# Feed-forward 3x3 convolution: moving operand read as one contiguous run over padded rows, with wider PSUM output, padded split tiles and a strided Gelu read

A Trainium2 kernel in raw Bass, reviewed for correctness before it was run.

## The reference

~~~python
import numpy as np
import jax
import jax.numpy as jnp
def _softmax(x, axis=-1):
    return jax.nn.softmax(x, axis=axis)
def _gelu(x):
    return jax.nn.gelu(x, approximate=True)
def _silu(x):
    return jax.nn.silu(x)
def _sigmoid(x):
    return jax.nn.sigmoid(x)
def _layernorm(x, axis=-1, eps=1e-05):
    m = jnp.mean(x, axis=axis, keepdims=True)
    v = jnp.var(x, axis=axis, keepdims=True)
    return (x - m) / jnp.sqrt(v + eps)
def _scatter_add(tgt, idx, src, axis=0):
    return tgt.at[idx].add(src)
def _segment_sum(src, seg, n):
    return jax.ops.segment_sum(src, seg, n)
kernel_name = 'mk_conv_seq_d2_conv_nhwc192_r4_908793'
def setup_inputs(seed: int=0):
    np.random.seed(seed)
    _w = jnp.asarray
    def _rec_inputs():
        import jax
        import jax.numpy as jnp
        _gk = jax.random.key(seed)
        x = -0.000357 + 1 * jax.random.normal(jax.random.fold_in(_gk, 1), (32, 56, 56, 48), jnp.float32)
        return x
    x = _rec_inputs()
    def _L0_conv_setup():
        import jax, jax.numpy as jnp
        import numpy as np
        from jax import lax
        def quick_gelu(x):
            return x * jax.nn.sigmoid(1.702 * x)
        key = jax.random.key(seed)
        ks = jax.random.split(key, 12)
        B, H, W, C, D, M = (32, 56, 56, 48, 16, 8)
        g = lambda k, shape, s: jax.random.normal(k, shape, jnp.float32) * s
        return {'x': jax.random.normal(ks[0], (B, H, W, C), jnp.float32), 'W1': g(ks[1], (16, C), 0.05), 'b1': jnp.zeros((16,), jnp.float32), 'W2': g(ks[2], (16, 16), 0.05), 'b2': jnp.zeros((16,), jnp.float32), 'mask_token': g(ks[3], (M, 16), 0.05), 'Wh': g(ks[4], (D * D * 9, 16), 0.02), 'bh': g(ks[5], (D * D * 9,), 0.02), 'Wd': g(ks[6], (D, C), 0.05), 'bd': jnp.zeros((D,), jnp.float32), 'Wu': g(ks[7], (C, D), 0.02), 'bu': jnp.zeros((C,), jnp.float32)}
    _L0_conv_all = _L0_conv_setup()
    _L0_conv_in = {k: v for k, v in _L0_conv_all.items() if k in ('W1', 'b1', 'W2', 'b2', 'mask_token', 'Wh', 'bh', 'Wd', 'bd', 'Wu', 'bu')}
    del _L0_conv_all
    def _L1_conv_setup():
        import jax, jax.numpy as jnp
        import numpy as np
        B, H, W, C = (32, 56, 56, 48)
        WS, SHIFT, HEADS = (7, 3, 6)
        HEAD_DIM = C // HEADS
        SCALE = 0.17677669529663687
        HIDDEN = 4 * C
        N = WS * WS
        EPS = 0.001
        def _rel_index(ws):
            coords = np.stack(np.meshgrid(np.arange(ws), np.arange(ws), indexing='ij')).reshape(2, -1)
            rel = (coords[:, :, None] - coords[:, None, :]).transpose(1, 2, 0)
            rel[:, :, 0] += ws - 1
            rel[:, :, 1] += ws - 1
            rel[:, :, 0] *= 2 * ws - 1
            return rel.sum(-1)
        def _attn_mask(h, w, ws, ss):
            img = np.zeros((h, w), np.float32)
            cnt = 0
            for hs in (slice(0, -ws), slice(-ws, -ss), slice(-ss, None)):
                for wsl in (slice(0, -ws), slice(-ws, -ss), slice(-ss, None)):
                    img[hs, wsl] = cnt
                    cnt += 1
            win = img.reshape(h // ws, ws, w // ws, ws).transpose(0, 2, 1, 3).reshape(-1, ws * ws)
            diff = win[:, None, :] - win[:, :, None]
            return np.where(diff != 0, -100.0, 0.0).astype(np.float32)
        REL_IDX = jnp.asarray(_rel_index(WS).reshape(-1))
        ATTN_MASK = jnp.asarray(_attn_mask(H, W, WS, SHIFT))
        NW = ATTN_MASK.shape[0]
        def _window_partition(x, ws):
            b, h, w, c = x.shape
            x = x.reshape(b, h // ws, ws, w // ws, ws, c).transpose(0, 1, 3, 2, 4, 5)
            return x.reshape(-1, ws, ws, c)
        def _window_reverse(x, ws, h, w):
            c = x.shape[-1]
            x = x.reshape(-1, h // ws, w // ws, ws, ws, c).transpose(0, 1, 3, 2, 4, 5)
            return x.reshape(-1, h, w, c)
        def _layer_norm(x, g, b):
            mu = jnp.mean(x, axis=-1, keepdims=True)
            var = jnp.var(x, axis=-1, keepdims=True)
            return (x - mu) * jax.lax.rsqrt(var + EPS) * g + b
        def _forward(x, ln1_g, ln1_b, w_qkv, b_qkv, bias_table, w_proj, b_proj, ln2_g, ln2_b, w_ffn1, bn1_scale, bn1_shift, w_ffn2, bn2_scale, bn2_shift):
            shortcut = x
            h = _layer_norm(x, ln1_g, ln1_b)
            h = jnp.roll(h, (-SHIFT, -SHIFT), axis=(1, 2))
            xw = _window_partition(h, WS).reshape(-1, N, C)
            qkv = xw @ w_qkv + b_qkv
            qkv = qkv.reshape(-1, N, 3, HEADS, HEAD_DIM).transpose(2, 0, 3, 1, 4)
            q, k, v = (qkv[0] * SCALE, qkv[1], qkv[2])
            attn = jnp.einsum('whnd,whmd->whnm', q, k)
            rel_bias = bias_table[REL_IDX].reshape(N, N, HEADS).transpose(2, 0, 1)
            attn = attn + rel_bias[None]
            attn = attn.reshape(-1, NW, HEADS, N, N) + ATTN_MASK[None, :, None]
            attn = jax.nn.softmax(attn.reshape(-1, HEADS, N, N), axis=-1)
            o = jnp.einsum('whnm,whmd->whnd', attn, v)
            o = o.transpose(0, 2, 1, 3).reshape(-1, N, C)
            o = o @ w_proj + b_proj
            o = _window_reverse(o.reshape(-1, WS, WS, C), WS, H, W)
            o = jnp.roll(o, (SHIFT, SHIFT), axis=(1, 2))
            x = shortcut + o
            y = _layer_norm(x, ln2_g, ln2_b)
            dn = ('NHWC', 'HWIO', 'NHWC')
            y = jax.lax.conv_general_dilated(y, w_ffn1, (1, 1), 'SAME', dimension_numbers=dn)
            y = y * bn1_scale + bn1_shift
            y = jax.nn.gelu(y, approximate=False)
            y = jax.lax.conv_general_dilated(y, w_ffn2, (1, 1), 'SAME', dimension_numbers=dn)
            y = y * bn2_scale + bn2_shift
            return x + y
        key = jax.random.key(seed)
        ks = jax.random.split(key, 8)
        s = lambda n: 0.02
        return {'x': jax.random.normal(ks[0], (B, H, W, C), jnp.float32), 'ln1_g': jnp.ones((C,), jnp.float32), 'ln1_b': jnp.zeros((C,), jnp.float32), 'w_qkv': jax.random.normal(ks[1], (C, 3 * C), jnp.float32) * C ** (-0.5), 'b_qkv': jnp.zeros((3 * C,), jnp.float32), 'bias_table': jax.random.truncated_normal(ks[2], -2.0, 2.0, ((2 * WS - 1) ** 2, HEADS), jnp.float32) * 0.02, 'w_proj': jax.random.normal(ks[3], (C, C), jnp.float32) * C ** (-0.5), 'b_proj': jnp.zeros((C,), jnp.float32), 'ln2_g': jnp.ones((C,), jnp.float32), 'ln2_b': jnp.zeros((C,), jnp.float32), 'w_ffn1': jax.random.normal(ks[4], (3, 3, C, HIDDEN), jnp.float32) * (9 * C) ** (-0.5), 'bn1_scale': jnp.ones((HIDDEN,), jnp.float32), 'bn1_shift': jnp.zeros((HIDDEN,), jnp.float32), 'w_ffn2': jax.random.normal(ks[5], (1, 1, HIDDEN, C), jnp.float32) * HIDDEN ** (-0.5), 'bn2_scale': jnp.ones((C,), jnp.float32), 'bn2_shift': jnp.zeros((C,), jnp.float32)}
    _L1_conv_all = _L1_conv_setup()
    _L1_conv_in = {k: v for k, v in _L1_conv_all.items() if k in ('ln1_g', 'ln1_b', 'w_qkv', 'b_qkv', 'bias_table', 'w_proj', 'b_proj', 'ln2_g', 'ln2_b', 'w_ffn1', 'bn1_scale', 'bn1_shift', 'w_ffn2', 'bn2_scale', 'bn2_shift')}
    del _L1_conv_all
    return {'x': x, 'L0_conv_W1': _L0_conv_in['W1'], 'L0_conv_b1': _L0_conv_in['b1'], 'L0_conv_W2': _L0_conv_in['W2'], 'L0_conv_b2': _L0_conv_in['b2'], 'L0_conv_mask_token': _L0_conv_in['mask_token'], 'L0_conv_Wh': _L0_conv_in['Wh'], 'L0_conv_bh': _L0_conv_in['bh'], 'L0_conv_Wd': _L0_conv_in['Wd'], 'L0_conv_bd': _L0_conv_in['bd'], 'L0_conv_Wu': _L0_conv_in['Wu'], 'L0_conv_bu': _L0_conv_in['bu'], 'L1_conv_ln1_g': _L1_conv_in['ln1_g'], 'L1_conv_ln1_b': _L1_conv_in['ln1_b'], 'L1_conv_w_qkv': _L1_conv_in['w_qkv'], 'L1_conv_b_qkv': _L1_conv_in['b_qkv'], 'L1_conv_bias_table': _L1_conv_in['bias_table'], 'L1_conv_w_proj': _L1_conv_in['w_proj'], 'L1_conv_b_proj': _L1_conv_in['b_proj'], 'L1_conv_ln2_g': _L1_conv_in['ln2_g'], 'L1_conv_ln2_b': _L1_conv_in['ln2_b'], 'L1_conv_w_ffn1': _L1_conv_in['w_ffn1'], 'L1_conv_bn1_scale': _L1_conv_in['bn1_scale'], 'L1_conv_bn1_shift': _L1_conv_in['bn1_shift'], 'L1_conv_w_ffn2': _L1_conv_in['w_ffn2'], 'L1_conv_bn2_scale': _L1_conv_in['bn2_scale'], 'L1_conv_bn2_shift': _L1_conv_in['bn2_shift']}
def reference(x, L0_conv_W1, L0_conv_b1, L0_conv_W2, L0_conv_b2, L0_conv_mask_token, L0_conv_Wh, L0_conv_bh, L0_conv_Wd, L0_conv_bd, L0_conv_Wu, L0_conv_bu, L1_conv_ln1_g, L1_conv_ln1_b, L1_conv_w_qkv, L1_conv_b_qkv, L1_conv_bias_table, L1_conv_w_proj, L1_conv_b_proj, L1_conv_ln2_g, L1_conv_ln2_b, L1_conv_w_ffn1, L1_conv_bn1_scale, L1_conv_bn1_shift, L1_conv_w_ffn2, L1_conv_bn2_scale, L1_conv_bn2_shift):
    import jax
    import jax.numpy as jnp
    def _L0_conv_ref(x, W1, b1, W2, b2, mask_token, Wh, bh, Wd, bd, Wu, bu):
        import jax, jax.numpy as jnp
        import numpy as np
        from jax import lax
        def quick_gelu(x):
            return x * jax.nn.sigmoid(1.702 * x)
        B, H, W_, C = x.shape
        D = Wd.shape[0]
        M = mask_token.shape[0]
        pf = jax.nn.relu(jnp.einsum('bhwc,kc->bhwk', x, W1) + b1)
        pf = jnp.einsum('bhwk,jk->bhwj', pf, W2) + b2
        mask = jnp.einsum('bhwk,mk->mbhw', pf, mask_token)
        mask = jax.nn.softmax(mask.reshape(M, B, -1), axis=-1).reshape(M, B, H, W_)
        mwf = (mask.sum(0)[..., None] * pf).sum(axis=(1, 2))
        conv_w = (jnp.einsum('bk,ok->bo', mwf, Wh) + bh).reshape(B, D, D, 3, 3)
        xd = jnp.einsum('bhwc,dc->bhwd', x, Wd) + bd
        xp = quick_gelu(xd.transpose(0, 3, 1, 2))
        def conv1(xi, wi):
            return lax.conv_general_dilated(xi[None], wi, (1, 1), [(1, 1), (1, 1)])[0]
        xc = jax.vmap(conv1)(xp, conv_w)
        xd2 = quick_gelu(xc.transpose(0, 2, 3, 1))
        xu = jnp.einsum('bhwd,cd->bhwc', xd2, Wu) + bu
        return xu + x
    def _L1_conv_ref(x, ln1_g, ln1_b, w_qkv, b_qkv, bias_table, w_proj, b_proj, ln2_g, ln2_b, w_ffn1, bn1_scale, bn1_shift, w_ffn2, bn2_scale, bn2_shift):
        import jax, jax.numpy as jnp
        import numpy as np
        B, H, W, C = (32, 56, 56, 48)
        WS, SHIFT, HEADS = (7, 3, 6)
        HEAD_DIM = C // HEADS
        SCALE = 0.17677669529663687
        HIDDEN = 4 * C
        N = WS * WS
        EPS = 0.001
        def _rel_index(ws):
            coords = np.stack(np.meshgrid(np.arange(ws), np.arange(ws), indexing='ij')).reshape(2, -1)
            rel = (coords[:, :, None] - coords[:, None, :]).transpose(1, 2, 0)
            rel[:, :, 0] += ws - 1
            rel[:, :, 1] += ws - 1
            rel[:, :, 0] *= 2 * ws - 1
            return rel.sum(-1)
        def _attn_mask(h, w, ws, ss):
            img = np.zeros((h, w), np.float32)
            cnt = 0
            for hs in (slice(0, -ws), slice(-ws, -ss), slice(-ss, None)):
                for wsl in (slice(0, -ws), slice(-ws, -ss), slice(-ss, None)):
                    img[hs, wsl] = cnt
                    cnt += 1
            win = img.reshape(h // ws, ws, w // ws, ws).transpose(0, 2, 1, 3).reshape(-1, ws * ws)
            diff = win[:, None, :] - win[:, :, None]
            return np.where(diff != 0, -100.0, 0.0).astype(np.float32)
        REL_IDX = jnp.asarray(_rel_index(WS).reshape(-1))
        ATTN_MASK = jnp.asarray(_attn_mask(H, W, WS, SHIFT))
        NW = ATTN_MASK.shape[0]
        def _window_partition(x, ws):
            b, h, w, c = x.shape
            x = x.reshape(b, h // ws, ws, w // ws, ws, c).transpose(0, 1, 3, 2, 4, 5)
            return x.reshape(-1, ws, ws, c)
        def _window_reverse(x, ws, h, w):
            c = x.shape[-1]
            x = x.reshape(-1, h // ws, w // ws, ws, ws, c).transpose(0, 1, 3, 2, 4, 5)
            return x.reshape(-1, h, w, c)
        def _layer_norm(x, g, b):
            mu = jnp.mean(x, axis=-1, keepdims=True)
            var = jnp.var(x, axis=-1, keepdims=True)
            return (x - mu) * jax.lax.rsqrt(var + EPS) * g + b
        def _forward(x, ln1_g, ln1_b, w_qkv, b_qkv, bias_table, w_proj, b_proj, ln2_g, ln2_b, w_ffn1, bn1_scale, bn1_shift, w_ffn2, bn2_scale, bn2_shift):
            shortcut = x
            h = _layer_norm(x, ln1_g, ln1_b)
            h = jnp.roll(h, (-SHIFT, -SHIFT), axis=(1, 2))
            xw = _window_partition(h, WS).reshape(-1, N, C)
            qkv = xw @ w_qkv + b_qkv
            qkv = qkv.reshape(-1, N, 3, HEADS, HEAD_DIM).transpose(2, 0, 3, 1, 4)
            q, k, v = (qkv[0] * SCALE, qkv[1], qkv[2])
            attn = jnp.einsum('whnd,whmd->whnm', q, k)
            rel_bias = bias_table[REL_IDX].reshape(N, N, HEADS).transpose(2, 0, 1)
            attn = attn + rel_bias[None]
            attn = attn.reshape(-1, NW, HEADS, N, N) + ATTN_MASK[None, :, None]
            attn = jax.nn.softmax(attn.reshape(-1, HEADS, N, N), axis=-1)
            o = jnp.einsum('whnm,whmd->whnd', attn, v)
            o = o.transpose(0, 2, 1, 3).reshape(-1, N, C)
            o = o @ w_proj + b_proj
            o = _window_reverse(o.reshape(-1, WS, WS, C), WS, H, W)
            o = jnp.roll(o, (SHIFT, SHIFT), axis=(1, 2))
            x = shortcut + o
            y = _layer_norm(x, ln2_g, ln2_b)
            dn = ('NHWC', 'HWIO', 'NHWC')
            y = jax.lax.conv_general_dilated(y, w_ffn1, (1, 1), 'SAME', dimension_numbers=dn)
            y = y * bn1_scale + bn1_shift
            y = jax.nn.gelu(y, approximate=False)
            y = jax.lax.conv_general_dilated(y, w_ffn2, (1, 1), 'SAME', dimension_numbers=dn)
            y = y * bn2_scale + bn2_shift
            return x + y
        return _forward(x, ln1_g, ln1_b, w_qkv, b_qkv, bias_table, w_proj, b_proj, ln2_g, ln2_b, w_ffn1, bn1_scale, bn1_shift, w_ffn2, bn2_scale, bn2_shift)
    def _gn(v, G=32, eps=1e-05):
        B_, H_, W_, C_ = v.shape
        g = v.reshape(B_, H_, W_, G, C_ // G)
        m = jnp.mean(g, axis=(1, 2, 4), keepdims=True)
        s = jnp.var(g, axis=(1, 2, 4), keepdims=True)
        return ((g - m) / jnp.sqrt(s + eps)).reshape(v.shape)
    def _ln_c(v, eps=1e-06):
        m = jnp.mean(v, axis=-1, keepdims=True)
        s = jnp.var(v, axis=-1, keepdims=True)
        return (v - m) / jnp.sqrt(s + eps)
    def _ln_t(v, eps=1e-05):
        m = jnp.mean(v, axis=-1, keepdims=True)
        s = jnp.var(v, axis=-1, keepdims=True)
        return (v - m) / jnp.sqrt(s + eps)
    def _to_tokens(v):
        B_, H_, W_, C_ = v.shape
        return v.reshape(B_, H_ * W_, C_)
    def _from_tokens(t, like):
        return t.reshape(like.shape)
    x = _L0_conv_ref(x, L0_conv_W1, L0_conv_b1, L0_conv_W2, L0_conv_b2, L0_conv_mask_token, L0_conv_Wh, L0_conv_bh, L0_conv_Wd, L0_conv_bd, L0_conv_Wu, L0_conv_bu)
    x = _L1_conv_ref(x, L1_conv_ln1_g, L1_conv_ln1_b, L1_conv_w_qkv, L1_conv_b_qkv, L1_conv_bias_table, L1_conv_w_proj, L1_conv_b_proj, L1_conv_ln2_g, L1_conv_ln2_b, L1_conv_w_ffn1, L1_conv_bn1_scale, L1_conv_bn1_shift, L1_conv_w_ffn2, L1_conv_bn2_scale, L1_conv_bn2_shift)
    return x
_drawn_inputs = setup_inputs
def setup_inputs(seed=0):
    import zlib
    import numpy as np
    out = dict(_drawn_inputs(seed))
    spreads = {'L0_conv_b1': (0.0, 0.8),
     'L0_conv_b2': (0.0, 0.8),
     'L0_conv_bd': (0.0, 0.8),
     'L0_conv_bu': (0.0, 2.0),
     'L1_conv_ln1_g': (1.0, 0.6),
     'L1_conv_ln1_b': (0.0, 0.8),
     'L1_conv_b_qkv': (0.0, 0.8),
     'L1_conv_b_proj': (0.0, 2.0),
     'L1_conv_ln2_g': (1.0, 0.6),
     'L1_conv_ln2_b': (0.0, 0.8),
     'L1_conv_bn1_scale': (1.0, 0.6),
     'L1_conv_bn1_shift': (0.0, 2.0),
     'L1_conv_bn2_scale': (1.0, 0.6),
     'L1_conv_bn2_shift': (0.0, 2.0)}
    factors = {'L0_conv_W1': 8.0,
     'L0_conv_W2': 8.0,
     'L0_conv_mask_token': 8.0,
     'L0_conv_Wh': 7.467,
     'L0_conv_bh': 32.769,
     'L0_conv_Wd': 8.0,
     'L0_conv_Wu': 7.821,
     'L1_conv_bias_table': 64.0,
     'L1_conv_w_qkv': 8.0,
     'L1_conv_w_proj': 8.0,
     'L1_conv_w_ffn1': 8.0,
     'L1_conv_w_ffn2': 8.0}
    for name, (base, spread) in spreads.items():
        noise = np.random.default_rng([zlib.crc32(name.encode()), seed]).standard_normal(out[name].shape)
        drawn = base * np.exp(spread * noise) if base else spread * noise
        out[name] = jnp.asarray(drawn.astype(out[name].dtype))
    for name, factor in factors.items():
        out[name] = (out[name] * factor).astype(out[name].dtype)
    return out
~~~

## The kernel before

This version passed the check below.

Parts that the change does not touch are left out, as marked.

~~~python
from contextlib import ExitStack
import numpy as np
import concourse.bass as bass
from concourse import mybir
F32 = mybir.dt.float32
F32R = mybir.dt.float32r
ALU = mybir.AluOpType
ACT = mybir.ActivationFunctionType
AX = mybir.AxisListType
B, H, W, C = 32, 56, 56, 48
D, M = 16, 8
WS, SHIFT, HEADS = 7, 3, 6
HD = C // HEADS
HID = 4 * C
N = WS * WS
NWC = W // WS
HW = H * W
SCALE = 0.17677669529663687
EPS = 1e-3
TAPS = 9
GI = 128 // D
PAIRS = GI // 2
GROUPS = B // GI
P1 = 2 * C
R1 = 8
T1 = R1 * W
C1 = H // R1
FIRST = 2
STORES = 5
BO = 64
PP = BO + C
T2 = WS * W
RC = H // WS
CHUNKS = RC * B // 2
OP = BO + C + HEADS
HN = HEADS * N
DUOS = NWC // 2
YW = W + 2
TY = WS * YW
XP = W + SHIFT
class Pack:
    def __init__(self, shapes):
        self.place, self.width = {}, 0
        for name, (rows, cols) in shapes.items():
            self.place[name] = (rows, self.width, cols)
            self.width += cols
    def at(self, tile, name):
        rows, start, cols = self.place[name]
        return tile[0:rows, start:start + cols]
    def filled(self, arrays):
        out = np.zeros((128, self.width), np.float32)
        for name, (rows, start, cols) in self.place.items():
            out[0:rows, start:start + cols] = arrays[name].reshape(rows, cols)
        return out
PACK1 = Pack({
    "w1d": (P1, 4 * D), "w2": (128, 128), "mt": (128, GI * M),
    "wh": (128, 2 * TAPS * D), "bh": (D, TAPS * D), "wu": (128, PAIRS * P1),
    "b1": (128, 1), "b2": (128, 1), "bd": (128, 1), "bu": (P1, 1),
    "same_image": (GI * M, 128), "same_k": (128, 128), "image": (128, GI), "ci": (128, 2 * D),
    "spread_ci": (D, 128),
})
PACK2 = Pack({
    "wq": (PP, PP), "wk": (PP, PP), "wv": (PP, 2 * C), "wvd": (PP, PP), "wp": (PP, PP),
    "g1": (PP, 1), "be1": (PP, 1), "bq": (PP, 1), "bk": (PP, 1), "bv": (PP, 1), "bp": (PP, 1),
    "g2": (PP, 1), "be2": (PP, 1), "rel": (2 * N, HN), "masked": (2 * N, 4 * N),
    "center": (PP, PP), "sum": (PP, PP), "head": (PP, HEADS), "eps": (PP, 1),
    "couple": (2 * N, 2), "vones": (2 * N, HEADS // 2 * HEADS), "den": (OP, PP),
    "ident": (2 * N, 2 * N),
})
PACK3 = Pack({
    "wa": (128, 3 * HID), "wb": (PP, HID), "wf2": (HID // 2, 2 * C),
    "s1": (HID // 2, 2), "t1": (HID // 2, 2), "s2": (C, 1), "t2": (C, 1),
})
def layer0(nc, x, pack, x1s):
    ctx = ExitStack()
    with ctx:
        def sb(name, shape, dtype=F32):
            return ctx.enter_context(nc.sbuf_tensor(name, shape, dtype))
        def sem(name):
            return ctx.enter_context(nc.semaphore(name))
        cw = sb("cw1", [128, PACK1.width])
        xt = [sb(f"xt{k}", [P1, PAIRS, HW]) for k in range(2)]
        hidden = sb("hidden", [128, 2, T1])
        feat = sb("feat", [128, HW])
        mask = sb("mask", [GI * M, HW])
        mid = sb("mid", [128, 2, T1])
        down_hi = sb("down_hi", [128, H + 2, W + 2], F32R)
        down_lo = sb("down_lo", [128, H + 2, W + 2], F32R)
        conv_hi, conv_lo = sb("conv_hi", [128, 2, T1], F32R), sb("conv_lo", [128, 2, T1], F32R)
        cw_hi, cw_lo = sb("cw_hi", [128, TAPS, D], F32R), sb("cw_lo", [128, TAPS, D], F32R)
        cwt_hi = sb("cwt_hi", [128, TAPS, GI, D], F32R)
# ... lines 92 to 103 left out
        ps = [ctx.enter_context(nc.psum_tensor(f"pa{i}", [128, 512], F32)) for i in range(8)]
# ... lines 105 to 119 left out
        def w(name):
            return PACK1.at(cw, name)
        wh = w("wh").rearrange("c (s n) -> c s n", s=2)
        ci = w("ci").rearrange("c (s n) -> c s n", s=2)
        def cols(c):
            return slice(c * T1, (c + 1) * T1)
        block = ctx.enter_context(nc.Block())
        @block.sync
        def _(sp):
            sp.dma_start(cw[:, :], pack).then_inc(weights_in, 16)
            def load(k, g):
                for part, signal in ((slice(0, FIRST * T1), x_in[k]), (slice(FIRST * T1, HW), x_rest_in[k])):
                    for p in range(PAIRS):
                        sp.dma_start(xt[k][:, p, part], x[bass.ds((g * PAIRS + p) * P1, P1), part]).then_inc(signal, 16)
# ... lines 134 to 157 left out
        def _(pool):
# ... lines 159 to 161 left out
            with pool.Fori(0, GROUPS) as g:
                for c in range(C1):
                    inner = (slice(None), slice(1 + c * R1, 1 + (c + 1) * R1), slice(1, 1 + W))
                    pool.wait_ge(down_hi_set, g * C1 + c + 1)
                    pool.tensor_tensor(down_lo[inner], mid[:, c % 2, :].rearrange("q (r n) -> q r n", r=R1), down_hi[inner],
                                       ALU.subtract).then_inc(down_split, 1)
                for c in range(C1):
# ... lines 169 to 172 left out
        def _(pe):
            pe.wait_ge(weights_in, 16)
            pe.wait_ge(wu_set, 1)
            with pe.Fori(0, GROUPS // 2) as gg:
                for k in range(2):
                    g = gg * 2 + k
                    pe.wait_ge(x_in[k], gg * (PAIRS * 16) + PAIRS * 16)
                    for c in range(C1 + 2):
                        if c == FIRST:
                            pe.wait_ge(x_rest_in[k], gg * (PAIRS * 16) + PAIRS * 16)
                        if c < C1:
                            if c == 1:
                                pe.wait_ge(x1_done, g * (C1 * PAIRS) + 1)
                            for p in range(PAIRS):
                                if c >= 2 and p % 2 == 0:
                                    pe.wait_ge(relu_done, (g * C1 + c - 2) * 2 + p // 2 + 1)
                                mm = pe.matmul(ps[2 * (c % 2) + p // 2][64 * (p % 2):64 * (p % 2) + 64, 0:T1],
                                               w("w1d"), xt[k][:, p, cols(c)], start=True, stop=True)
                                if p % 2 == 1:
                                    mm.then_inc(in_mm, 1)
                        if 1 <= c <= C1:
                            pe.wait_ge(relu_done, (g * C1 + c) * 2)
                            if c >= 3:
                                pe.wait_ge(feat_done, g * C1 + c - 2)
                            pe.matmul(ps[4 + (c - 1) % 2][:, 0:T1], w("w2"), hidden[:, (c - 1) % 2, :],
                                      start=True, stop=True).then_inc(w2_done, 1)
                        if c >= 2:
                            pe.wait_ge(feat_done, g * C1 + c - 1)
                            if c >= 4:
                                pe.wait_ge(logit_done, g * C1 + c - 3)
                            pe.matmul(ps[6 + c % 2][0:GI * M, 0:T1], w("mt"), feat[:, cols(c - 2)],
                                      start=True, stop=True).then_inc(mt_done, 1)
                    pe.wait_ge(msel_done, g + 1)
                    for c in range(C1):
                        if c >= 2:
                            pe.wait_ge(part_done, g * C1 + c - 1)
                        pe.matmul(ps[6 + c % 2][:, 0:T1], msel[:, :], mask[:, cols(c)],
                                  start=True, stop=True).then_inc(msum_done, 1)
                    pe.wait_ge(mdiag_done, g + 1)
                    pe.matmul(ps[4][:, 0:GI], w("same_k"), mdiag[:, :], start=True, stop=True).then_inc(rep_done, 1)
                    pe.wait_ge(mrep_done, 2 * g + 2)
                    for s in range(2):
                        pe.matmul(ps[5][:, 0:TAPS * D], mrep[:, s, :, :].rearrange("q i c -> q (i c)"), wh[:, s, :],
                                  start=s == 0, stop=False)
                    pe.matmul(ps[5][:, 0:TAPS * D], w("spread_ci"), w("bh"), start=False, stop=True).then_inc(cw_done, 1)
                    pe.wait_ge(cwt_hi_set, g + 1)
                    pe.wait_ge(down_split, g * C1 + C1)
                    for c in range(C1 + 1):
                        if c < C1:
                            if c >= 2:
                                pe.wait_ge(gelu_done, g * C1 + c - 1)
                            for i, (weights, image) in enumerate(((cwt_hi, down_hi), (cwt_hi, down_lo), (cwt_lo, down_hi))):
                                if c == 0 and i == 2:
                                    pe.wait_ge(cwt_set, g + 1)
                                for t in range(TAPS):
                                    mm = pe.matmul(ps[c % 2][:, 0:T1], weights[:, t, :, :].rearrange("q i c -> q (i c)"),
                                                   image[:, c * R1 + t // 3:c * R1 + t // 3 + R1, t % 3:t % 3 + W],
                                                   start=i == 0 and t == 0, stop=i == 2 and t == TAPS - 1)
                            mm.then_inc(conv_done, 1)
                        if c >= 1:
                            pe.wait_ge(conv_split, g * C1 + c)
                            for p in range(PAIRS):
                                if c >= 2:
                                    pe.wait_ge(x1_done, (g * C1 + c - 2) * PAIRS + p + 2)
                                rows = slice(p * P1, (p + 1) * P1)
                                for i, (weights, image) in enumerate(((wu_hi, conv_hi), (wu_lo, conv_hi), (wu_hi, conv_lo))):
                                    mm = pe.matmul(ps[2 + p][0:P1, 0:T1], weights[:, rows], image[:, (c - 1) % 2, :],
                                                   start=i == 0, stop=i == 2)
                                mm.then_inc(up_done, 1)
        @block.scalar
        def _(act):
            act.wait_ge(weights_in, 16)
            act.wait_ge(pad_zero, 1)
            with act.Fori(0, GROUPS // 2) as gg:
                for k in range(2):
                    g = gg * 2 + k
                    for c in range(C1 + 1):
                        if c < C1:
                            if c >= 2:
                                act.wait_ge(down_split, g * C1 + c - 1)
                            for q in range(2):
                                act.wait_ge(in_mm, (g * C1 + c) * 2 + q + 1)
                                for i in range(2):
                                    rows = slice(64 * q + 32 * i, 64 * q + 32 * i + 32)
                                    ins = act.activation(mid[rows, c % 2, :], ps[2 * (c % 2) + q][64 * i + 32:64 * i + 64, 0:T1],
                                                         ACT.Gelu_apprx_sigmoid, bias=w("bd")[rows, :])
                                ins.then_inc(down_done, 1)
                            act.wait_ge(down_done, (g * C1 + c) * 2 + 2)
                            act.activation(down_hi[:, 1 + c * R1:1 + (c + 1) * R1, 1:1 + W],
                                           mid[:, c % 2, :].rearrange("q (r n) -> q r n", r=R1), ACT.Copy).then_inc(down_hi_set, 1)
                        if c >= 1:
                            act.wait_ge(w2_done, g * C1 + c)
                            act.activation(feat[:, cols(c - 1)], ps[4 + (c - 1) % 2][:, 0:T1], ACT.Identity,
                                           bias=w("b2")).then_inc(feat_done, 1)
                    act.wait_ge(nmax_done, g + 1)
                    act.activation(mask[:, :], mask[:, :], ACT.Exp, bias=nmax[:, :],
                                   accum_out=lsum[:, :]).then_inc(exp_done, 1)
                    for c in range(C1):
                        act.wait_ge(conv_done, g * C1 + c + 1)
                        if c >= 2:
                            act.wait_ge(up_done, (g * C1 + c - 1) * PAIRS)
                        act.activation(mid[:, c % 2, :], ps[c % 2][:, 0:T1], ACT.Gelu_apprx_sigmoid).then_inc(gelu_done, 1)
                        act.wait_ge(gelu_done, g * C1 + c + 1)
                        act.activation(conv_hi[:, c % 2, :], mid[:, c % 2, :], ACT.Copy).then_inc(conv_hi_set, 1)
# ... lines 277 to 345 left out
def attention(nc, x1s, pack, x2s, ys):
    ctx = ExitStack()
    with ctx:
        def sb(name, shape, dtype=F32):
            return ctx.enter_context(nc.sbuf_tensor(name, shape, dtype))
        def sem(name):
            return ctx.enter_context(nc.semaphore(name))
# ... lines 353 to 380 left out
        ps_s = [ctx.enter_context(nc.psum_tensor(f"ps_s{i}", [128, 512], F32)) for i in range(3)]
        ps_t = ctx.enter_context(nc.psum_tensor("ps_t", [128, 2, 512], F32))
        ps_o = ctx.enter_context(nc.psum_tensor("ps_o", [128, 512], F32))
        ps_m = [ctx.enter_context(nc.psum_tensor(f"ps_m{i}", [128, 512], F32)) for i in range(2)]
# ... lines 385 to 534 left out
        def _(pe):
# ... lines 536 to 564 left out
            def values(n, d, a):
# ... lines 566 to 577 left out
                mm.then_inc(pv_mm, 1)
            def misc(bank, lhs, rhs, signal):
                pe.matmul(ps_m[bank][0:PP, 0:T2], lhs, rhs, start=True, stop=True).then_inc(signal, 1)
            def sum_squares(bank, hi, lo, signal):
                pe.matmul(ps_m[bank][0:PP, 0:T2], sum_r[:, :], hi[:, :], start=True, stop=False)
                pe.matmul(ps_m[bank][0:PP, 0:T2], sum_r[:, :], lo[:, :], start=False, stop=True).then_inc(signal, 1)
            def center(n, a):
                pe.wait_ge(wrapped, n + 1)
# ... lines 586 to 592 left out
            def keys(n):
                misc(0, wks[:, :], h[:, :, 0, :], k_mm)
            def value_rows(n, half):
                if half == 0:
                    pe.wait_ge(h_twice, n + 1)
# ... lines 598 to 686 left out
        def _(act):
# ... lines 688 to 706 left out
            def queries(n, a):
# ... lines 708 to 710 left out
                for i in range(2):
                    rows = slice(BO * i, BO * i + C)
                    act.activation(qbd[a][rows, :, i * N:(i + 1) * N], ps_m[1][rows, 0:T2].rearrange("c (w k) -> c w k", w=NWC),
                                   ACT.Identity, bias=bqs[rows, :]).then_inc(q_set, 1)
            def keys(n):
                act.wait_ge(k_mm, n + 1)
                if at_edges(n)[1]:
                    act.wait_ge(kex_set, n * NWC)
                act.activation(ks[:, :, :], ps_m[0][0:PP, 0:T2].rearrange("c (w k) -> c w k", w=NWC),
                               ACT.Identity, bias=bks[:, :]).then_inc(k_set, 1)
            def outputs(n, half, a):
                act.wait_ge(pv_mm, n * DUOS + 2 * half + 2)
                for i, rows in enumerate((slice(0, BO), slice(BO, OP))):
                    ins = act.activation(
                        osb[a][rows, :, half * 4 * WS:(half + 1) * 4 * WS].rearrange("c r (w k) -> c w r k", w=4),
                        ps_o[rows, 0:4 * OP].rearrange("c (w n) -> c w n", w=4)[:, :, i * N:(i + 1) * N].rearrange(
                            "c w (r k) -> c w r k", r=WS), ACT.Copy)
                ins.then_inc(o_set, 1)
# ... lines 729 to 823 left out
        def _(dve):
# ... lines 825 to 882 left out
            def residual_in(n, a):
# ... lines 884 to 886 left out
                dve.tensor_scalar(xres[a][:, :, :], xin[a][:, :, SHIFT:XP], bps[:, 0:1], None, op0=ALU.add).then_inc(xres_set, 1)
            def value_rows(n, half, a):
                dve.wait_ge(v_mm, n * 2 + half + 1)
                if half == 0 and at_edges(n)[0]:
                    dve.wait_ge(pv_mm, n * DUOS - DUOS)
                rows = ps_m[1 - half][0:2 * N, 0:4 * 2 * C].rearrange("q (w i c) -> q w i c", w=4, i=2)
                to = vex[a][:, half * 4:half * 4 + 4, :, :]
                for head in range(HEADS):
                    own = slice(head * HD, (head + 1) * HD)
                    ins = dve.tensor_scalar(
                        to[:, :, head // 2, 0:2 * BO].rearrange("q w (i c) -> q w i c", i=2)[:, :, :, own],
                        rows[:, :, :, own], w("couple")[:, head % 2:head % 2 + 1], None, op0=ALU.mult)
                ins.then_inc(v_set, 1)
            def y_affine(n, a):
# ... lines 901 to 910 left out
                add_tables(n, 2, low)
                shift(n, 2)
                if before2:
                    y_affine(n - 2, a)
                add_tables(n, 3, low)
                if after:
                    value_rows(n + 1, 0, 1 - a)
                shift(n, 3)
                if after:
                    value_rows(n + 1, 1, 1 - a)
                if before:
                    residual(n - 1, m - 1 + a, 1 - a)
                if after:
                    residual_in(n + 1, 1 - a)
            normalize(0)
            residual_in(0, 0)
            dve.wait_ge(vones_set, 1)
            value_rows(0, 0, 0)
            value_rows(0, 1, 0)
            body.engine = dve
            each_chunk(body)
            n = CHUNKS - 1
            y_affine(n - 1, 0)
            residual(n, CHUNKS // 2 - 1, 1)
            y_affine(n, 1)
def feed_forward(nc, x2s, ys, pack, out):
    ctx = ExitStack()
    with ctx:
        def sb(name, shape, dtype=F32):
            return ctx.enter_context(nc.sbuf_tensor(name, shape, dtype))
        def sem(name):
            return ctx.enter_context(nc.semaphore(name))
        half = HID // 2
        rest = 128 - 2 * C
        slots = 4
        first_rows = 2 * R1
        cw = sb("cw3", [128, PACK3.width])
        wa_hi, wa_lo = sb("wa_hi", [128, 3 * HID], F32R), sb("wa_lo", [128, 3 * HID], F32R)
        wb_hi, wb_lo = sb("wb_hi", [PP, HID], F32R), sb("wb_lo", [PP, HID], F32R)
        wf_hi, wf_lo = sb("wf_hi", [half, 2 * C], F32R), sb("wf_lo", [half, 2 * C], F32R)
        ya = sb("ya", [128, H * YW])
        yb = sb("yb", [BO, H * YW])
        ya_hi = [sb(f"ya_hi{a}", [128, H * YW], F32R) for a in range(2)]
        ya_lo = [sb(f"ya_lo{a}", [128, H * YW], F32R) for a in range(2)]
        yb_sp = [sb(f"yb_sp{a}", [PP, H * YW], F32R) for a in range(2)]
        xr = [sb(f"xr{a}", [C, HW]) for a in range(2)]
        hid = sb("hid", [half, slots, T1])
        hid_hi, hid_lo = sb("hid_hi", [half, slots, T1], F32R), sb("hid_lo", [half, slots, T1], F32R)
        ps_h = [ctx.enter_context(nc.psum_tensor(f"ps_h{i}", [128, 512], F32)) for i in range(slots)]
        ps_f = [ctx.enter_context(nc.psum_tensor(f"ps_f{i}", [128, 512], F32)) for i in range(2)]
        weights_in, ya_zeroed, yb_zeroed = sem("ff_weights_in"), sem("ya_zeroed"), sem("yb_zeroed")
        w_hi_set, w_lo_set = sem("w_hi_set"), sem("w_lo_set")
        ya_in, yb_in = sem("ya_in"), sem("yb_in")
        x2_in = [sem(f"x2_in{a}") for a in range(2)]
        out_done = [sem(f"out_done{a}") for a in range(2)]
        ya_hi_set, yb_hi_set, y_lo_set = sem("ya_hi_set"), sem("yb_hi_set"), sem("y_lo_set")
        first_hi_set, first_lo_set = sem("first_hi_set"), sem("first_lo_set")
        h_mm, gelu_done, f_mm, shift_added, result = sem("h_mm"), sem("ff_gelu_done"), sem("f_mm"), sem("shift_added"), sem("result")
        hid_hi_set, hid_lo_set = sem("hid_hi_set"), sem("hid_lo_set")
        Y_DMAS, X_DMAS = 9, 3
        def w(name):
            return PACK3.at(cw, name)
        def by_column(tile):
            return tile[:, :].rearrange("q (k m) -> q k m", k=3)
        block = ctx.enter_context(nc.Block())
        @block.sync
        def _(sp):
            sp.dma_start(cw[:, :], pack).then_inc(weights_in, 16)
            def load_rows(pair, a, tile, first, channels, shift, move, signal):
                count = channels.stop - channels.start
                src = ys[:, pair, a * C + channels.start:a * C + channels.stop, :]
                mid = (RC - 1) * WS
                to = (SHIFT + 1 - shift) * YW - move
                sp.dma_start(tile[first:first + count, to:to + mid * YW].rearrange("c (n t) -> c n t", n=RC - 1),
                             src[0:RC - 1, :, :].rearrange("n c t -> c n t")).then_inc(signal, 16)
                low = H - SHIFT - mid - (1 if shift == 0 else 0)
                to += mid * YW
                sp.dma_start(tile[first:first + count, to:to + low * YW], src[RC - 1, :, 0:low * YW]).then_inc(signal, 16)
                skip = 1 if shift == 2 else 0
                start = (H - SHIFT - mid + skip) * YW + move
                size = (SHIFT - skip) * YW - move
                to = (skip + 1 - shift) * YW
                sp.dma_start(tile[first:first + count, to:to + size], src[RC - 1, :, start:start + size]).then_inc(signal, 16)
            def load_ya(pair, a):
                load_rows(pair, a, ya, 0, slice(0, C), 0, 0, ya_in)
                load_rows(pair, a, ya, C, slice(0, C), 1, 0, ya_in)
                load_rows(pair, a, ya, 2 * C, slice(0, rest), 2, 0, ya_in)
            def load_yb(pair, a):
                for kw in range(3):
                    load_rows(pair, a, yb, kw * (C - rest), slice(rest, C), 2, kw, yb_in)
            def load_x(pair, a):
                src = x2s[:, pair, a * C:(a + 1) * C, :]
                mid, edge = (RC - 1) * T2, SHIFT * W
                sp.dma_start(xr[a][:, edge:edge + mid].rearrange("c (n t) -> c n t", n=RC - 1),
                             src[0:RC - 1, :, :].rearrange("n c t -> c n t")).then_inc(x2_in[a], 16)
                sp.dma_start(xr[a][:, edge + mid:HW], src[RC - 1, :, 0:T2 - edge]).then_inc(x2_in[a], 16)
                sp.dma_start(xr[a][:, 0:edge], src[RC - 1, :, T2 - edge:T2]).then_inc(x2_in[a], 16)
            sp.wait_ge(ya_zeroed, 1)
            load_ya(0, 0)
            sp.wait_ge(yb_zeroed, 1)
            load_yb(0, 0)
            load_x(0, 0)
            load_x(0, 1)
            sp.wait_ge(y_lo_set, 2)
            load_ya(0, 1)
            load_yb(0, 1)
            with sp.Fori(0, B // 2 - 1) as m:
                for a in range(2):
                    image = m * 2 + a
                    sp.wait_ge(y_lo_set, image * 2 + 4)
                    load_ya(m + 1, a)
                    load_yb(m + 1, a)
                    sp.wait_ge(result, image * C1 + C1)
                    sp.dma_start(out[image, :, :], xr[a][:, :]).then_inc(out_done[a], 16)
                    sp.wait_ge(out_done[a], m * 16 + 16)
                    load_x(m + 1, a)
            for a in range(2):
                sp.wait_ge(result, (B - 2 + a) * C1 + C1)
                sp.dma_start(out[B - 2 + a, :, :], xr[a][:, :]).then_inc(out_done[a], 16)
            for a in range(2):
                sp.wait_ge(out_done[a], B // 2 * 16)
        @block.gpsimd
        def _(pool):
            for row in (0, H - 1):
                ins = pool.memset(ya[:, row * YW:(row + 1) * YW], 0.0)
            ins.then_inc(ya_zeroed, 1)
            def images(m):
                for U in range(4 * C1):
                    pool.wait_ge(hid_hi_set, m * (4 * C1) + U + 1)
                    pool.tensor_tensor(hid_lo[:, U % slots, :], hid[:, U % slots, :], hid_hi[:, U % slots, :],
                                       ALU.subtract).then_inc(hid_lo_set, 1)
            with pool.Fori(0, B // 2) as m:
                images(m)
        @block.tensor
        def _(pe):
            def convolve(bank, a, c, k):
                rows = slice(c * R1, (c + 1) * R1)
                hidden = slice(k * half, (k + 1) * half)
                def pixels(tile, kw):
                    return tile.rearrange("q (r n) -> q r n", r=H)[:, rows, kw:kw + W]
                for kw in range(3):
                    for i, (weights, image) in enumerate(((wa_hi, ya_hi), (wa_hi, ya_lo), (wa_lo, ya_hi))):
                        pe.matmul(ps_h[bank][0:half, 0:T1], by_column(weights)[:, kw, hidden],
                                  pixels(image[a][:, :], kw), start=kw == 0 and i == 0, stop=False)
                pe.matmul(ps_h[bank][0:half, 0:T1], wb_hi[:, hidden], pixels(yb_sp[a][:, :], 0), start=False, stop=False)
                pe.matmul(ps_h[bank][0:half, 0:T1], wb_lo[:, hidden], pixels(yb_sp[a][:, :], 0),
                          start=False, stop=True).then_inc(h_mm, 1)
            def feed_back(t, T):
                pe.wait_ge(hid_lo_set, 2 * t + 2)
                if not isinstance(t, int) or t >= 2:
                    pe.wait_ge(result, t - 1)
                for k in range(2):
                    slot, m = (2 * T + k) % slots, slice(k * C, (k + 1) * C)
                    for i, (weights, hidden) in enumerate(((wf_hi, hid_hi), (wf_lo, hid_hi), (wf_hi, hid_lo))):
                        mm = pe.matmul(ps_f[T % 2][0:C, 0:T1], weights[:, m], hidden[:, slot, :],
                                       start=k == 0 and i == 0, stop=k == 1 and i == 2)
                mm.then_inc(f_mm, 1)
            def images(m):
                for a in range(2):
                    start = isinstance(m, int) and a == 0
                    if start:
                        pe.wait_ge(first_lo_set, 2)
                    else:
                        pe.wait_ge(y_lo_set, m * 4 + a * 2 + 2)
                    for c in range(C1):
                        if start and c == first_rows // R1:
                            pe.wait_ge(y_lo_set, 2)
                        T = a * C1 + c
                        t = m * (2 * C1) + T
                        for k in range(2):
                            if not isinstance(m, int) or t * 2 + k >= slots:
                                pe.wait_ge(gelu_done, t * 2 + k - slots + 1)
                            convolve((2 * T + k) % slots, a, c, k)
                        if not isinstance(m, int) or t >= 1:
                            feed_back(t - 1, (T - 1) % (2 * C1))
            pe.wait_ge(w_lo_set, 3)
            images(0)
            with pe.Fori(1, B // 2) as m:
                images(m)
            feed_back(B * C1 - 1, 2 * C1 - 1)
        @block.scalar
        def _(act):
            def images(m):
                for U in range(4 * C1):
                    u = m * (4 * C1) + U
                    act.wait_ge(h_mm, u + 1)
                    if not isinstance(m, int) or u >= slots:
                        act.wait_ge(f_mm, m * (2 * C1) + (U - slots) // 2 + 1)
                    act.activation(hid[:, U % slots, :], ps_h[U % slots][0:half, 0:T1], ACT.Gelu,
                                   bias=w("t1")[:, U % 2:U % 2 + 1], scale=w("s1")[:, U % 2:U % 2 + 1]).then_inc(gelu_done, 1)
                    act.wait_ge(gelu_done, u + 1)
                    act.activation(hid_hi[:, U % slots, :], hid[:, U % slots, :], ACT.Copy).then_inc(hid_hi_set, 1)
            act.wait_ge(weights_in, 16)
            images(0)
            with act.Fori(1, B // 2) as m:
                images(m)
        @block.vector
        def _(dve):
            dve.memset(yb[:, (H - 1) * YW - 2:], 0.0)
            dve.memset(yb[BO // 2:BO, 0:(H - 1) * YW - 2], 0.0).then_inc(yb_zeroed, 1)
            dve.wait_ge(weights_in, 16)
            dve.tensor_copy(wa_hi[:, :], w("wa")).then_inc(w_hi_set, 1)
            dve.tensor_copy(wb_hi[:, :], w("wb")).then_inc(w_hi_set, 1)
            dve.tensor_copy(wf_hi[:, :], w("wf2")).then_inc(w_hi_set, 1)
            dve.wait_ge(w_hi_set, 3)
            dve.tensor_tensor(wf_lo[:, :], w("wf2"), wf_hi[:, :], ALU.subtract).then_inc(w_lo_set, 1)
            dve.tensor_tensor(wa_lo[:, :], w("wa"), wa_hi[:, :], ALU.subtract).then_inc(w_lo_set, 1)
            dve.tensor_tensor(wb_lo[:, :], w("wb"), wb_hi[:, :], ALU.subtract).then_inc(w_lo_set, 1)
            def split_hi_a(a, px, signal):
                return dve.tensor_copy(ya_hi[a][:, px], ya[:, px]).then_inc(signal, 1)
            def split_hi_b(a, px, signal):
                return dve.tensor_copy(yb_sp[a][0:BO, px], yb[:, px]).then_inc(signal, 1)
            def split_lo_a(a, px, signal):
                return dve.tensor_tensor(ya_lo[a][:, px], ya[:, px], ya_hi[a][:, px], ALU.subtract).then_inc(signal, 1)
            def split_lo_b(a, px, signal):
                return dve.tensor_tensor(yb_sp[a][BO:PP, px], yb[0:C, px], yb_sp[a][0:C, px], ALU.subtract).then_inc(signal, 1)
            def split(image, a, step, px=slice(0, H * YW)):
                if step == 0:
                    dve.wait_ge(ya_in, image * (Y_DMAS * 16) + Y_DMAS * 16)
                    split_hi_a(a, px, ya_hi_set)
                elif step == 1:
                    dve.wait_ge(yb_in, image * (Y_DMAS * 16) + Y_DMAS * 16)
                    split_hi_b(a, px, yb_hi_set)
                elif step == 2:
                    dve.wait_ge(ya_hi_set, image + 1)
                    split_lo_a(a, px, y_lo_set)
                else:
                    dve.wait_ge(yb_hi_set, image + 1)
                    split_lo_b(a, px, y_lo_set)
            def add_shift(m, a):
                dve.wait_ge(x2_in[a], m * (X_DMAS * 16) + X_DMAS * 16)
                dve.tensor_scalar(xr[a][:, :], xr[a][:, :], w("t2"), None, op0=ALU.add).then_inc(shift_added, 1)
            def image_done(m, a, split_next):
                image = m * 2 + a
                dve.wait_ge(shift_added, image + 1)
                for c in range(C1):
                    dve.wait_ge(f_mm, image * C1 + c + 1)
                    cols = slice(c * T1, (c + 1) * T1)
                    dve.scalar_tensor_tensor(out=xr[a][:, cols], in0=ps_f[(a * C1 + c) % 2][0:C, 0:T1], scalar=w("s2"),
                                             in1=xr[a][:, cols], op0=ALU.mult, op1=ALU.add).then_inc(result, 1)
                    if split_next and 1 <= c <= 4:
                        split(image + 1, 1 - a, c - 1)
            first, others = slice(0, first_rows * YW), slice(first_rows * YW, H * YW)
            dve.wait_ge(ya_in, Y_DMAS * 16)
            split_hi_a(0, first, first_hi_set)
# ... lines 1156 to 1170 left out
def program(nc, x, pack1, pack2, pack3, out):
    scratch = (RC, B // 2, 2 * C, T2)
    x1s = nc.dram_tensor("x1_chunks", scratch, F32, kind="Internal").ap()
    x2s = nc.dram_tensor("x2_chunks", scratch, F32, kind="Internal").ap()
    ys = nc.dram_tensor("y_chunks", (RC, B // 2, 2 * C, TY), F32, kind="Internal").ap()
    def chunks(s):
        return s.rearrange("n p c t -> (n p) c t")
    layer0(nc, x, pack1, x1s)
    attention(nc, chunks(x1s), pack2, chunks(x2s), chunks(ys))
    feed_forward(nc, x2s, ys, pack3, out)
def packed_layer0(W1, b1, W2, b2, mask_token, Wh, bh, Wd, bd, Wu, bu):
# ... lines 1182 to 1198 left out
    spread = np.tile(np.eye(D, dtype=np.float32), (1, GI))
    return PACK1.filled({
        "w1d": w1d, "w2": w2, "mt": mt, "wh": wh, "bh": bht, "wu": wu,
        "b1": np.tile(b1, GI), "b2": np.tile(b2, GI), "bd": np.tile(bd, GI), "bu": np.tile(bu, 2),
# ... lines 1203 to 1205 left out
def both(v):
    out = np.zeros((PP,) + v.shape[1:], np.float32)
    out[0:C] = v
    out[BO:PP] = v
    return out
def diagonal(v):
    out = np.zeros((PP, PP), np.float32)
    out[0:C, 0:C] = v
    out[BO:PP, BO:PP] = v
    return out
def packed_attention(ln1_g, ln1_b, w_qkv, b_qkv, bias_table, w_proj, b_proj, ln2_g, ln2_b):
    r, c = (v.reshape(-1) for v in np.meshgrid(np.arange(WS), np.arange(WS), indexing="ij"))
# ... lines 1218 to 1235 left out
    den[C, C:BO] = 1
    third = [slice(i * C, (i + 1) * C) for i in range(3)]
    return PACK2.filled({
        "wq": diagonal(w_qkv[:, third[0]]), "wk": diagonal(w_qkv[:, third[1]]), "wv": wv,
        "wvd": diagonal(w_qkv[:, third[2]]), "wp": diagonal(w_proj),
# ... lines 1241 to 1247 left out
def packed_feed_forward(w_ffn1, bn1_scale, bn1_shift, w_ffn2, bn2_scale, bn2_shift):
    rest = 128 - 2 * C
    half = HID // 2
    taps = w_ffn1.transpose(1, 0, 2, 3)
    wa = taps.reshape(3, 3 * C, HID)[:, 0:128].transpose(1, 0, 2)
    wb = both(taps[:, 2, rest:].reshape(C, HID))
    wf2 = w_ffn2.reshape(2, half, C).transpose(1, 0, 2)
    return PACK3.filled({
        "wa": wa, "wb": wb, "wf2": wf2, "s1": bn1_scale.reshape(2, half).T, "t1": bn1_shift.reshape(2, half).T,
        "s2": bn2_scale, "t2": bn2_shift,
    })
def kernel(x, **weights):
    import concourse.bacc as bacc
    from concourse.bass_utils import run_bass_kernel_spmd
    a = {name: np.asarray(v) for name, v in weights.items()}
    def take(prefix, *names):
        return [a[prefix + name] for name in names]
    arrays = {
        "x": np.ascontiguousarray(np.asarray(x).reshape(B, HW, C).transpose(0, 2, 1)).reshape(B * C, HW),
# ... lines 1267 to 1271 left out
    }
    nc = bacc.Bacc("TRN2", target_bir_lowering=False, num_devices=1)
    aps = [nc.dram_tensor(name, v.shape, F32, kind="ExternalInput").ap() for name, v in arrays.items()]
    out = nc.dram_tensor("out", (B, C, HW), F32, kind="ExternalOutput").ap()
    program(nc, *aps, out)
    result = run_bass_kernel_spmd(nc, [arrays], core_ids=[0])
    return np.ascontiguousarray(result.results[0]["out"].transpose(0, 2, 1)).reshape(B, H, W, C)
~~~

## The change

The first feed-forward convolution now streams each chunk of eight padded rows as a single contiguous run of `TC = R1 * YW` columns, instead of eight separate 56-column rows. The two junk columns at the end of each row go to PSUM and are dropped by the Gelu, which reads only `[:, :, 0:W]` of each row. The split tiles `ya_hi` and `ya_lo` gain two zeroed columns, so the last chunk's shifted reads stay inside the tile. The aim is a simple access pattern for the matmuls with unchanged results.

~~~diff
--- before.py
+++ after.py
@@ -36,8 +36,9 @@
 HN = HEADS * N
 DUOS = NWC // 2
 YW = W + 2
 TY = WS * YW
+TC = R1 * YW
 XP = W + SHIFT
 class Pack:
     def __init__(self, shapes):
         self.place, self.width = {}, 0
@@ -949,10 +950,10 @@
         wb_hi, wb_lo = sb("wb_hi", [PP, HID], F32R), sb("wb_lo", [PP, HID], F32R)
         wf_hi, wf_lo = sb("wf_hi", [half, 2 * C], F32R), sb("wf_lo", [half, 2 * C], F32R)
         ya = sb("ya", [128, H * YW])
         yb = sb("yb", [BO, H * YW])
-        ya_hi = [sb(f"ya_hi{a}", [128, H * YW], F32R) for a in range(2)]
-        ya_lo = [sb(f"ya_lo{a}", [128, H * YW], F32R) for a in range(2)]
+        ya_hi = [sb(f"ya_hi{a}", [128, H * YW + 2], F32R) for a in range(2)]
+        ya_lo = [sb(f"ya_lo{a}", [128, H * YW + 2], F32R) for a in range(2)]
         yb_sp = [sb(f"yb_sp{a}", [PP, H * YW], F32R) for a in range(2)]
         xr = [sb(f"xr{a}", [C, HW]) for a in range(2)]
         hid = sb("hid", [half, slots, T1])
         hid_hi, hid_lo = sb("hid_hi", [half, slots, T1], F32R), sb("hid_lo", [half, slots, T1], F32R)
@@ -1043,18 +1044,17 @@
                 images(m)
         @block.tensor
         def _(pe):
             def convolve(bank, a, c, k):
-                rows = slice(c * R1, (c + 1) * R1)
                 hidden = slice(k * half, (k + 1) * half)
                 def pixels(tile, kw):
-                    return tile.rearrange("q (r n) -> q r n", r=H)[:, rows, kw:kw + W]
+                    return tile[:, c * TC + kw:(c + 1) * TC + kw]
                 for kw in range(3):
                     for i, (weights, image) in enumerate(((wa_hi, ya_hi), (wa_hi, ya_lo), (wa_lo, ya_hi))):
-                        pe.matmul(ps_h[bank][0:half, 0:T1], by_column(weights)[:, kw, hidden],
+                        pe.matmul(ps_h[bank][0:half, 0:TC], by_column(weights)[:, kw, hidden],
                                   pixels(image[a][:, :], kw), start=kw == 0 and i == 0, stop=False)
-                pe.matmul(ps_h[bank][0:half, 0:T1], wb_hi[:, hidden], pixels(yb_sp[a][:, :], 0), start=False, stop=False)
-                pe.matmul(ps_h[bank][0:half, 0:T1], wb_lo[:, hidden], pixels(yb_sp[a][:, :], 0),
+                pe.matmul(ps_h[bank][0:half, 0:TC], wb_hi[:, hidden], pixels(yb_sp[a][:, :], 0), start=False, stop=False)
+                pe.matmul(ps_h[bank][0:half, 0:TC], wb_lo[:, hidden], pixels(yb_sp[a][:, :], 0),
                           start=False, stop=True).then_inc(h_mm, 1)
             def feed_back(t, T):
                 pe.wait_ge(hid_lo_set, 2 * t + 2)
                 if not isinstance(t, int) or t >= 2:
@@ -1095,9 +1095,10 @@
                     u = m * (4 * C1) + U
                     act.wait_ge(h_mm, u + 1)
                     if not isinstance(m, int) or u >= slots:
                         act.wait_ge(f_mm, m * (2 * C1) + (U - slots) // 2 + 1)
-                    act.activation(hid[:, U % slots, :], ps_h[U % slots][0:half, 0:T1], ACT.Gelu,
+                    act.activation(hid[:, U % slots, :].rearrange("q (r n) -> q r n", r=R1),
+                                   ps_h[U % slots][0:half, 0:TC].rearrange("q (r n) -> q r n", r=R1)[:, :, 0:W], ACT.Gelu,
                                    bias=w("t1")[:, U % 2:U % 2 + 1], scale=w("s1")[:, U % 2:U % 2 + 1]).then_inc(gelu_done, 1)
                     act.wait_ge(gelu_done, u + 1)
                     act.activation(hid_hi[:, U % slots, :], hid[:, U % slots, :], ACT.Copy).then_inc(hid_hi_set, 1)
             act.wait_ge(weights_in, 16)
@@ -1106,8 +1107,11 @@
                 images(m)
         @block.vector
         def _(dve):
             dve.memset(yb[:, (H - 1) * YW - 2:], 0.0)
+            for a in range(2):
+                dve.memset(ya_hi[a][:, H * YW:].bitcast(F32), 0.0)
+                dve.memset(ya_lo[a][:, H * YW:].bitcast(F32), 0.0)
             dve.memset(yb[BO // 2:BO, 0:(H - 1) * YW - 2], 0.0).then_inc(yb_zeroed, 1)
             dve.wait_ge(weights_in, 16)
             dve.tensor_copy(wa_hi[:, :], w("wa")).then_inc(w_hi_set, 1)
             dve.tensor_copy(wb_hi[:, :], w("wb")).then_inc(w_hi_set, 1)
~~~

## The check

The check is the build for the chip, then a run in the instruction-level simulator with its race detector on. The run must end, and the outputs must be finite and agree with the reference within bounds. The ways it can end:

A. it passes
B. a data race: two accesses to the same memory (SBUF, PSUM or DRAM) that nothing orders, a PSUM bank conflict among them
C. a semaphore race: a wait that different increments can meet, or an increment or clear that is not ordered with a wait and can change what the wait sees
D. deadlock or hang: instructions wait on each other for ever, whether the build finds the cycle, the simulator stops, or the run times out
E. NaN or inf turns up in an output or on the way
F. wrong values: finite, but they differ from the reference by more than the check allows
G. a read of memory that was never written or still holds another tile's data, or an access out of bounds
H. the build refuses the kernel: no space, an operand or instruction that the hardware rules do not allow, or a check of the builder such as low-precision accumulation
I. the chip stops the program with an error

## The review, before the run

**Sizes.** `YW` is 58, `TC` is 464, and `H * YW` is 3248. A chunk at shift `kw` reads columns `c*464+kw` up to `(c+1)*464+kw`. For `c = 6, kw = 2` the end is 3250, exactly the new width of `ya_hi` and `ya_lo`. `yb_sp` is read only with `kw = 0`, so it ends at 3248. An output of 464 fp32 columns fits one 512-column bank. SBUF use in this phase is about 161 KB per partition, so the few added bytes fit.

**Layout.** Output column `r*58+w` at shift `kw` reads input column `r*58+w+kw`, the same pixel as before for `w < 56`. The Gelu reads `r=R1` rows of 58 cut to 56 and writes 8 x 56 into `hid`, so the shapes match. The junk columns 56 and 57 never leave PSUM. All eleven matmuls cover the same 464 columns, with `start` on the first only.

**Pad columns.** DVE zeroes them before any of its later increments. PE starts only after `first_lo_set` or `y_lo_set`, which come from later DVE instructions. The splits write `0:H * YW` and leave the pads alone. The `bitcast(F32)` memset of an fp32r tile carries a small build risk.

**Reach of the reads, chunk by chunk.** The old form stayed inside rows `8c..8c+7`. The new form at `kw = 1` reads one element of row `8(c+1)`, and at `kw = 2` two elements. From the second image on, this is safe: PE waits `pe.wait_ge(y_lo_set, m * 4 + a * 2 + 2)`, which covers the whole tile.

**The first image is different, and this is the place that deserves the least trust.** It is split in two parts: `first, others = slice(0, first_rows * YW), slice(first_rows * YW, H * YW)`. With `first_rows = 16`, `first` is columns 0..927 and `others` starts at 928. PE begins after `pe.wait_ge(first_lo_set, 2)`. It waits for the remainder only at `if start and c == first_rows // R1: pe.wait_ge(y_lo_set, 2)`, which is `c = 2`.

- `c = 0` reads up to column 465, inside `first`.
- `c = 1` reads 464..927 at `kw = 0`, 465..928 at `kw = 1`, and 466..929 at `kw = 2`.

Columns 928 and 929 of `ya_hi[0]` and `ya_lo[0]` belong to `others`. DVE writes them with the second-part splits, and the low part signals `y_lo_set`.

Nothing else orders them. For `t = 0` and `t = 1`, `t * 2 + k` is at most 3, so the `gelu_done` wait is skipped. `feed_back(0, ...)` comes after the convolutions of `c = 1`. The rest of the DVE start-up is not shown, but the wait at `c = 2` exists because the `others` splits follow the `first_lo_set` increments. So PE reads while DVE may still be writing.

The values land only in junk PSUM columns 462 and 463, so the result would stay right. A race detector judges the accesses, not the use of the result. Timing is also close: roughly 25 matmuls on PE against three DVE passes over 2320 columns. A read before the write could return stale or unwritten bytes.

**Reuse of split tiles.** The split of `image + 1` into slot `1 - a` starts after `f_mm` of chunk 1 of `image`. That comes after the last convolution that read the slot, and the longer reads do not change this.

**Semaphore counts.** `h_mm`, `gelu_done`, `hid_hi_set`, `hid_lo_set` and `f_mm` keep the same increments and waits. No new wait is added, so a deadlock is unlikely.

**PSUM.** Each `ps_h` bank is handed over by `h_mm` and `gelu_done` as before. The extra 16 columns are in the same bank.

A 0.03, B 0.86, C 0.01, D 0.01, E 0.02, F 0.01, G 0.03, H 0.03, I 0.00
Forecast: B

## The result

The version failed with a data race.

~~~text
RaceCondition: Single-core race (core 0)
READ(ya_hi0) without proper synchronization with prior op WRITE(ya_hi0) which is DVE instruction #4699, but this READ is only synchronized with DVE instructions through #4698.
Prior Instruction I-7088 : DVE TensorCopy wait:S[ya_in]>=144 out=[dt.float32r@ya_hi0_set+928:[[3250, 128], [1, 2320]]] in=[dt.float32@ya_set+928:[[3248, 128], [1, 2320]]]  update:S[ya_hi_set]++1
Current Instruction I-5663 :  PE Matmult out=[dt.float32@ps_h2_set:[[512, 96], [1, 464]]] in=[dt.float32r@ya_hi0_set+465:[[3250, 128], [1, 464]], dt.float32r@wa_hi_set+192:[[576, 128], [1, 96]]] start_tensor_calc=False stop_tensor_calc=False tile_size=(128, 128) tile_position=(0, 0) 
~~~

## The repair

A later version passed the same check. Against the failing version:

~~~diff
--- before.py
+++ after.py
@@ -1148,19 +1148,19 @@
                 image = m * 2 + a
                 dve.wait_ge(shift_added, image + 1)
                 for c in range(C1):
                     dve.wait_ge(f_mm, image * C1 + c + 1)
                     cols = slice(c * T1, (c + 1) * T1)
                     dve.scalar_tensor_tensor(out=xr[a][:, cols], in0=ps_f[(a * C1 + c) % 2][0:C, 0:T1], scalar=w("s2"),
                                              in1=xr[a][:, cols], op0=ALU.mult, op1=ALU.add).then_inc(result, 1)
                     if split_next and 1 <= c <= 4:
                         split(image + 1, 1 - a, c - 1)
-            first, others = slice(0, first_rows * YW), slice(first_rows * YW, H * YW)
+            first, others = slice(0, first_rows * YW + 2), slice(first_rows * YW + 2, H * YW)
             dve.wait_ge(ya_in, Y_DMAS * 16)
             split_hi_a(0, first, first_hi_set)
             dve.wait_ge(first_hi_set, 1)
             split_lo_a(0, first, first_lo_set)
             dve.wait_ge(yb_in, Y_DMAS * 16)
             split_hi_b(0, first, first_hi_set)
             dve.wait_ge(first_hi_set, 2)
             split_lo_b(0, first, first_lo_set)
             for step in range(4):
~~~

## Why

The change turns a row-wise read into a contiguous one: `return tile[:, c * TC + kw:(c + 1) * TC + kw]`. With `TC = R1 * YW` = 464, chunk `c` at shift `kw` now ends `kw` columns into the next chunk. The old form cut each row to `kw:kw + W`. For chunk 1 its last column was 15·58 + 2 + 55 = 927.

The start-up of image 0 depends on that limit. The tile is split in two parts, `first, others = slice(0, first_rows * YW), slice(first_rows * YW, H * YW)`. With `first_rows = 2 * R1` = 16 these are columns 0..927 and 928..3247. PE starts image 0 after `pe.wait_ge(first_lo_set, 2)`, which covers only the first part. It waits for the rest at `if start and c == first_rows // R1:`, that is at `c = 2`. Chunk 1 must therefore not touch column 928.

The new chunk 1 reads 464..927 at `kw = 0`, 465..928 at `kw = 1` and 466..929 at `kw = 2`. The tool names the first matmul that crosses:

- `ya_hi0_set+465` with 464 columns is `c = 1, kw = 1`, last column 928.
- `wa_hi_set+192` is the weight column block for `kw = 1` and `k = 0`, since each block is 192 wide.
- `ps_h2_set` is bank `(2 * T + k) % slots` = 2 for `T = 1, k = 0`.

The other access is the DVE `TensorCopy` at `ya_hi0_set+928` with 2320 columns, waiting on `S[ya_in]>=144` and incrementing `ya_hi_set`. That is step 0 of `split` for image 0 over `others`, since `Y_DMAS * 16` = 144. The two accesses share exactly one column, 928.

In code order the DVE issues `split_lo_b(0, first, first_lo_set)`, the second increment PE waits for, before the `for step in range(4):` loop. This agrees with the message: PE is ordered with DVE only through #4698, and the write is #4699.

No other wait closes the gap. At chunk 1 `t * 2 + k` is at most 3, so the `gelu_done` wait is skipped. `feed_back(0, ...)` comes after the convolutions of chunk 1. Later images wait for `y_lo_set`, which covers the whole tile.

The repair moves the boundary by two: `first, others = slice(0, first_rows * YW + 2), slice(first_rows * YW + 2, H * YW)`. The first part is now 0..929, and chunk 1 at `kw = 2` ends at 929. The same slice feeds `split_hi_a` and `split_lo_a`, so `ya_hi` and `ya_lo` are both covered before `first_lo_set` reaches 2. This cures the race, because every column PE reads is now written before the increments it waits for.

The source data is present, because `dve.wait_ge(ya_in, Y_DMAS * 16)` covers the whole image. The two extra columns for `yb_sp` are not needed, since it is read only at shift 0; they come along because the slice is shared. The pad columns, the memsets and the strided Gelu read are not altered by the repair and pass with it.

The report shows one conflict. It does not show whether the later reads at `kw = 2` or of `ya_lo` would also have been reported, though the arithmetic says they overlap `others` in the same way. It calls the DVE write the prior instruction, but gives no times.

## On a chip

By the code, this race should not change the output on a chip: in chunk 1, columns 928 and 929 feed only PSUM columns 462 and 463, which are row 7, positions 56 and 57, and the Gelu reads only `[:, :, 0:W]`. The Trainium skill ("Trainium Architecture — The Big Picture") calls unsynchronised access to shared memory a real hazard, so the read could return either old or new bytes there. No chip run is shown.

## The review in hindsight

The review was right, and it named the exact accesses. The deciding step was to list the column ranges chunk by chunk and compare them with the start-up split: "`c = 1` reads 464..927 at `kw = 0`, 465..928 at `kw = 1`, and 466..929 at `kw = 2`", against a first part that ends at 927.

It then closed the possible escapes with lines of code: the skipped `gelu_done` wait, the late `feed_back`, and the whole-tile `y_lo_set` wait that makes later images safe. It also kept two questions apart. The values reach only discarded PSUM columns, so wrong results were unlikely, yet the unordered access remained and the forecast followed that.

The remark that timing is "close" carried no weight. The message speaks of missing ordering, and gives no times. The DVE order for the second part was partly out of sight, and the review inferred it from the wait at `c = 2`; the lines shown with the repair, together with the instruction numbers in the message, confirm it.

## What to carry to other kernels

When an access pattern is widened so that it reads values which are later discarded, those extra reads still need ordering with their writer. Recompute the first and last element of every read and compare them with each partial-readiness boundary, not only with the end of the tile. Start-up paths that release a consumer after part of a buffer is ready deserve this check first, because the steady-state wait may cover the whole buffer and hide the problem.
